# A change to a kernel

A Trainium2 kernel in raw Bass. Each change is traced through the code before it is run; then its result is given, and at the end why.

## The inputs

From the reference program:

~~~python
kernel_name = 'mk_macaron_d1_jaxref_r4_24a286'
~~~

The reference program's inputs, by name, type and shape:

~~~text
L0_attn_x: float32 [2, 2048, 256]
L0_attn_Wq: float32 [256, 256]
L0_attn_bq: float32 [256]
L0_attn_Wk: float32 [256, 256]
L0_attn_bk: float32 [256]
L0_attn_Wv: float32 [256, 256]
L0_attn_bv: float32 [256]
L0_attn_Wo: float32 [256, 256]
L0_attn_bo: float32 [256]
L0_ffn_gate_w: float32 [16, 256]
L0_ffn_Wg: float32 [16, 512, 256]
L0_ffn_Wu: float32 [16, 512, 256]
L0_ffn_Wd: float32 [16, 256, 512]
L0_ffn_Ws_g: float32 [512, 256]
L0_ffn_Ws_u: float32 [512, 256]
L0_ffn_Ws_d: float32 [256, 512]
~~~

## The kernel

This version passes the check below. Parts that the changes do not touch are left out, as marked.

~~~python
import itertools
from contextlib import ExitStack
import numpy as np
B, S, D = 2, 2048, 256
N = B * S
P = 128
NT = N // P
TPB = S // P
NQ = NT // 4
E, F = 16, 512
CAP = S * 2 // E
H, HD = 16, 16
VW = HD + 1
DC = D // P
FC = F // P
ROW = D + E
WQ = 16
# ... lines 18 to 33 left out
ROWS_RING = 4
# ... lines 35 to 38 left out
class Signal:
    def __init__(self, sem, by):
        self.sem, self.by, self.base, self.total = sem, by, 0, 0
    def part(self, ins, amount):
        ins.then_inc(self.sem, amount)
        self.total += amount
    def done(self, ins):
        self.part(ins, self.by)
# ... lines 47 to 49 left out
    def at(self, n):
        return self.sem, self.base + int(n * self.by)
    def wait(self, eng, n):
        if n > 0:
            eng.wait_ge(*self.at(n))
class Steps:
    def __init__(self, sem, names):
        self.sem, self.names, self.K = sem, names, len(names)
        self.at = {n: k for k, n in enumerate(names)}
# ... lines 59 to 63 left out
    def wait(self, eng, name, i, d=0):
        v = self.value(name, i, d)
        if isinstance(v, int) and v <= 0:
            return
        eng.wait_ge(self.sem, v)
    def done(self, ins, name):
        assert self.names[self.next] == name, (self.names[self.next], name)
        self.next = (self.next + 1) % self.K
        ins.then_inc(self.sem, 1)
# ... lines 73 to 92 left out
        self.mode, self.S, self.V, self.P, self.free = None, 0, 0, 0, 0
        self.exps, self.scored, self.valued, self.masked = [], [], [], []
        self.ended, self.begin = {}, None
        self.before, self.step = None, None
# ... lines 97 to 101 left out
        o.mode, o.S, o.V, o.P, o.free = self.mode, self.S, self.V, self.P, self.free
        o.exps, o.scored, o.valued, o.masked = list(self.exps), list(self.scored), list(self.valued), list(self.masked)
        o.ended = dict(self.ended)
        o.before, o.step = self, step
# ... lines 106 to 114 left out
        self.NU, self.NI = len(frees), len(source)
# ... lines 116 to 129 left out
        u, at = o.S, o.pe
# ... lines 131 to 147 left out
        at = max(o.pe, o.exps[self.source[i]] + self.FREED)
# ... lines 149 to 175 left out
        n.pe, n.mode, n.P, n.free = max(o.pe + self.DRAIN, o.bank[j % 2]) + self.PIECE, "P", k + 1, w
# ... lines 177 to 228 left out
class Program:
    def __init__(self, nc, ins, out):
        import concourse.bass as bass
# ... lines 232 to 238 stand in the diff
        self.x1 = dram("x_after_ffn1", [N, D])
        self.x2 = dram("x_after_attn", [N, D])
        self.table = dram("token_table", [N, ROW])
        self.qk = [dram(n, [B * H * 2 * HD, S]) for n in ("q_rows", "k_rows")]
        self.shift = dram("shift", [B * H, 2, S])
    def counter(self, name, by=1):
        if name not in self.signals:
            self.signals[name] = Signal(self.own.sem(name), by)
        return self.signals[name]
    def region(self, st, name, size):
        at = self.nc.sbuf_base + -self.nc.sbuf_base % 32
        st.sb(name, [P, size // 4])
        assert self.nc.sbuf_base == at + size
        return lambda n_, shape, dt, off=0: self.nc.alloc_sbuf_tensor_at(
            f"{name}_{n_}_{self.nc.next_id()}", shape, dt, offset=at + off)
    def settle(self, eng):
        eng.sem_inc(self.settled, 1)
    def scope(self):
# ... lines 257 to 259 left out
        st.sb = lambda name, shape, dt=self.f32: st.enter_context(nc.sbuf_tensor(tag + name, shape, dt))
        st.ps = lambda name, shape, dt=self.f32: st.enter_context(nc.psum_tensor(tag + name, shape, dt))
        st.sem = lambda name: st.enter_context(nc.semaphore(tag + name))
# ... lines 263 to 266 left out
    def load_stack(self, eng, dst, a, b, head, sem):
        tab, ds = self.head_rows(a, b), self.bass.ds
        for lo, n in ((0, 2 * HD), (2 * HD, HD)) if a == 0 else ((0, HD), (HD, 2 * HD)):
            eng.dma_start(dst[lo:lo + n, :].bitcast(self.f32), tab[0:n, ds(head - b * H, 1), :]).then_inc(sem, 16)
# ... lines 271 to 274 left out
    def load_constants(self, st):
# ... lines 276 to 281 left out
        G = P // WQ
        route = st.sb("route", [P, P + G + 8 + 1 + B * E + P])
        self.route = route
        self.spread = route[:, 0:P]
        self.own_expert = route[:, P:P + G]
        self.own_column = route[:, P + G:P + G + 8]
        self.place = route[:, P + G + 8:P + G + 9]
        self.pick = route[:, P + G + 9:P + G + 9 + B * E]
        same_expert = route[:, P + G + 9 + B * E:]
        self.same_expert = st.sb("same_expert", [P, P], self.f16)
        self.bits = st.sb("bits", [P, NBITS], self.i32)
# ... lines 293 to 295 left out
        self.token_of = st.sb("token_of", [P, TPB, E], self.f16)
        self.lead = st.sb("lead", [P, 2, 4])
        self.last_rows = st.sb("last_rows", [P, 2, CAP // P], self.i32)
# ... lines 299 to 314 left out
        self.s_ident, self.s_masks, self.s_gate = self.own.sem("ident_in"), self.own.sem("masks_in"), self.own.sem("gate_in")
        self.s_const = self.own.sem("constants")
        s_eps = self.own.sem("eps")
# ... lines 318 to 340 left out
    def make_constants(self, g):
        ALU, at = self.ALU, 3 * 2 * E
# ... lines 343 to 345 left out
        g.tensor_tensor(self.gate[:, :, at + E:at + 2 * E], self.raw_gate[:, :, :], self.gate[:, :, at:at + E].bitcast(self.f32),
                        ALU.subtract).then_inc(self.s_const, 1)
    def make_masks(self, g):
        g.wait_ge(self.s_masks, 48)
        for k, m in enumerate((self.tri, self.ones)):
# ... lines 351 to 353 left out
        for tt in range(TPB):
            m = g.tensor_scalar(self.token_of[:, tt, :], self.place.to_broadcast([P, E]), float(tt * P), None, self.ALU.add)
        m.then_inc(self.s_const, 1)
    def ffn(self, x, out, first=0, ready=0, lead=False):
        nc, ALU, ACT, AX, bass = self.nc, self.ALU, self.ACT, self.AX, self.bass
        f32, f32r, bf16 = self.f32, self.f32r, self.bf16
        J, NI, W = NQ, NQ + E, 4 * P
        KN = 6
        with self.scope() as t:
            KB = 1024
            region = lambda name, size: self.region(t, name, size)
            base = nc.sbuf_base + -nc.sbuf_base % 32
            assert base == self.stage_at
            weights_at = [region("weights0", 24 * KB)]
            raw = [t.sb("raw_g", [P, DC, F]), t.sb("raw_u", [P, DC, F])]
            assert nc.sbuf_base == base + COLUMNS_AT[0] and COLUMNS_AT[1] == COLUMNS_AT[0] + 32 * KB
            columns_at = [region(f"columns{h}", 32 * KB) for h in range(2)]
            raw.append(t.sb("raw_d", [P, FC, D]))
            assert nc.sbuf_base == base + XQ_AT
            hidden_at = region("hidden", 32 * KB)
            weights_at.append(region("weights1", 24 * KB))
            XT = [self.columns[h][:, :, :, :] for h in range(2)]
# ... lines 376 to 381 stand in the diff
            gl, hf = t.sb("gl", [P, 2, W]), t.sb("hf", [P, 2, W])
            assert nc.sbuf_base == base + EO_AT
            region("eo", 8 * KB)
            eo = self.eo
# ... lines 386 to 392 stand in the diff
            mx = t.sb("mx", [P, NT])
            cand, either, drop = (t.sb(n_, [P, 1], self.i32) for n_ in ("cand", "either", "drop"))
            warm = t.sb("warm", [1, 1])
            ge, cnt = t.sb("ge", [P, 4 * P], bf16), t.sb("cnt", [P, 1], self.f16)
            pGU = t.ps("pGU", [P, 4, W])
            pD = t.ps("pD", [P, 2, 2, D])
            pX, pC = t.ps("pX", [P, W]), t.ps("pC", [P, W])
            spare = xr[:, :, :, :].rearrange("p k q w -> p k (q w)")
# ... lines 401 to 403 left out
            lgT = spare[:, 1, NT * E:NT * E + W]
# ... lines 405 to 424 left out
            column = lambda s: s if s < J else s % 2
# ... lines 426 to 436 left out
            piece_of = lambda h: slice(0, W) if h is None else slice(h * W // 2, (h + 1) * W // 2)
# ... lines 438 to 446 left out
            s_rows = [sig(f"gathered{k}", 64) for k in range(2)]
            s_sc = [sig(f"scattered{k}", 64) for k in range(2)]
            s_lg, s_lgT = sig("pe_lg"), sig("act_lgT")
            s_LT, s_L, s_turned, s_T, s_G, s_U, s_D, s_tot, s_rpe = (sig("pe_" + n_) for n_ in
                ("LT", "L", "rows", "T", "G", "U", "D", "tot", "route"))
            s_std, s_xn, s_xh, s_ex, s_gelu, s_hh, s_wh = (sig("act_" + n_) for n_ in
                ("std", "xn", "xh", "ex", "gelu", "hh", "wh"))
            s_st6, s_mv, s_rstd, s_shift, s_xl, s_soft, s_rowed, s_mul, s_hl, s_ev, s_wl, s_wt, s_dif, s_cnt, s_v, s_go, s_hot, s_idx = (
# ... lines 455 to 460 stand in the diff
            last_banks = (pD[:, 0, 0, :], pX[:, 0:D], pD[:, 1, 0, :], pC[:, 0:D])
            own_bank = lambda q: last_banks[q if lead else (1, 3, 0, 2)[q]]
            hooks = [(1, h) for h in "cfg"] + [(s, h) for s in range(2, J + 1) for h in "abcdefg"]
            search = {at: n for n, at in enumerate(hooks[:NBITS])}
            TE = TPB * E
            G = P // WQ
            NG = E // G
# ... lines 468 to 479 stand in the diff
            fits = spare[:, 1, 0:B * TE].rearrange("p (b t e) -> p b t e", b=B, e=E)
            mine = spare[:, 1, B * TE:2 * B * TE].rearrange("p (c w g) -> p c w g", w=8, g=G)
            hot_hi = columns_at[0]("hot_hi", [P, TPB * NG, WQ, G], self.f16)
            hot_lo = columns_at[0]("hot_lo", [P, WQ, TE], self.f16, 8 * KB)
            tok = columns_at[1]("tok", [P, WQ, TE], self.f16)
# ... lines 485 to 487 left out
            p_tok = pC[:, 0:NG * WQ * G].rearrange("p (n w) -> p n w", n=NG)
# ... lines 489 to 500 left out
            def masks(v):
                v.wait_ge(*s_rpe.at(1))
                link(v, v.tensor_copy(thr[:, :, :], by_expert))
                for b in range(B):
                    tb = thr[:, b, :].unsqueeze(1).unsqueeze(1).to_broadcast([P, 4, 4, E])
                    v.tensor_tensor(by_four(gt[:, b, :, :]), scores[:, :, b, :, :], tb, ALU.is_gt)
                    m = v.tensor_tensor(by_four(eq[:, b, :, :]), scores[:, :, b, :, :], tb, ALU.is_equal)
                link(v, m)
                s_go.bump(v)
                grouped(v, eq)
# ... lines 511 to 513 left out
            def select(v):
                v.wait_ge(*s_rpe.at(3))
                for b in range(B):
                    nb = need[:, b, :].unsqueeze(1).to_broadcast([P, TPB, E])
                    m = v.tensor_tensor(fits[:, b, :, :], p_rank[:, b, :, :], nb, ALU.is_le)
                link(v, m)
                link(v, v.tensor_tensor(flat(fits), flat(fits), flat(eq), ALU.mult))
                link(v, v.tensor_tensor(flat(sel), flat(fits), flat(gt), ALU.add))
                grouped(v, sel)
                s_go.bump(v)
            def slots(v):
                v.wait_ge(*s_rpe.at(4))
                link(v, v.scalar_tensor_tensor(rank, flat(sel), -FAR, pC[:, :], ALU.mult, ALU.add))
                link(v, v.tensor_scalar(rank, rank, FAR - 1.0, None, ALU.add))
                link(v, v.tensor_scalar(quot, rank, 1.0 / WQ, 0.5 / WQ - 0.5, ALU.mult, ALU.add))
            def digits(v):
                link(v, v.tensor_scalar(quot, quot, ROUND, None, ALU.add))
                link(v, v.tensor_scalar(quot, quot, ROUND, None, ALU.subtract))
                v.tensor_copy(hi[:, :], quot)
                link(v, v.scalar_tensor_tensor(lo[:, :], quot, -float(WQ), rank, ALU.mult, ALU.add))
            def one_hot(v, hot, part, b):
                for w_ in range(WQ):
                    src = part[:, b * TE:(b + 1) * TE]
                    m = v.tensor_scalar(hot(w_), src.rearrange("p (c g) -> p c g", g=G), float(w_), None, ALU.is_equal)
                return m
            def low_digit(v, b):
                s_rpe.wait(v, 4 + b)
                m = one_hot(v, lambda w_: hot_lo[:, w_, :].rearrange("p (c g) -> p c g", g=G), lo, b)
                s_hot.done(m)
            def high_digit(v, b):
                one_hot(v, lambda w_: hot_hi[:, :, w_, :], hi, b)
            def places(v, b):
                v.wait_ge(*s_hot.at(b + 1))
                tokens = self.token_of[:, :, :].rearrange("p t e -> p (t e)").unsqueeze(1).to_broadcast([P, WQ, TE])
                s_go.done(v.tensor_tensor(tok[:, :, :], hot_lo[:, :, :], tokens, ALU.mult))
            def columns_of(v, b):
                s_rpe.wait(v, 5 + b)
                mine_ = own[:, b, :, :, :].rearrange("p n w g -> p n (w g)")
                link(v, v.tensor_copy(mine_, p_tok))
                cols = own[:, b, :, :, :].rearrange("p n w g -> p (n w) g")
                link(v, v.tensor_tensor(cols, cols, self.own_expert.unsqueeze(1).to_broadcast([P, NG * WQ, G]), ALU.mult))
                if b == B - 1:
                    s_go.bump(v)
            def rows_of(v):
                v.wait_ge(*s_rpe.at(7))
                link(v, v.tensor_tensor(mine, pC[:, :].rearrange("p (c w g) -> p c w g", w=8, g=G),
                                        self.own_column.unsqueeze(1).unsqueeze(3).to_broadcast([P, B * NG * 2, 8, G]), ALU.mult))
                link(v, v.tensor_reduce(found[:, :, :, :, :].rearrange("p b n h g -> p (b n h) g"),
                                        mine.rearrange("p c w g -> p c g w"), AX.X, ALU.add))
                for b in range(B):
                    m = v.tensor_scalar(idx[:, :, b, :].rearrange("p (n g) h -> p n h g", g=G), found[:, b, :, :, :],
# ... lines 565 to 569 left out
            def counts(t_):
                t_.wait_ge(*s_go.at(2))
                for tt in range(TPB):
                    m = t_.matmul(by_expert, self.ones[:, :], gt[:, :, tt, :], start=tt == 0, stop=tt == TPB - 1)
                s_rpe.done(m)
            def ranks(t_, mask, go):
# ... lines 576 to 580 left out
                for g in range(NTG - 1):
                    m = t_.matmul(p_rank[:, :, TG * (g + 1):, :], self.ones[:, :],
                                  in_group[:, :, g, :].unsqueeze(2).to_broadcast([P, B, TPB - TG * (g + 1), E]),
                                  start=False, stop=g == NTG - 2)
                s_rpe.done(m)
            def tokens_of(t_, b):
                s_go.wait(t_, 5 + b)
                for g in range(NG):
                    for tt in range(TPB):
                        c0 = tt * E + g * G
                        m = t_.matmul(pC[:, g * WQ * G:(g + 1) * WQ * G].rearrange("p (w g) -> p w g", g=G),
                                      hot_hi[:, tt * NG + g, :, :].rearrange("p w g -> p (w g)"), tok[:, :, c0:c0 + G],
                                      start=tt == 0, stop=tt == TPB - 1)
                s_rpe.done(m)
            def spread_rows(t_):
                t_.wait_ge(*s_go.at(7))
                s_rpe.done(t_.matmul(pC[:, :], self.spread, own[:, :, :, :, :].rearrange("p b n w g -> p (b n w g)"),
# ... lines 598 to 605 left out
            route_pe = {(R - 1, "g"): [spread_thresholds], (R, "a"): [counts], (R, "b"): [lambda t_: ranks(t_, eq, 3)],
                        (R, "e"): [lambda t_: ranks(t_, sel, 4)], (R + 1, "d"): [lambda t_: tokens_of(t_, 0)],
# ... lines 608 to 610 left out
            shared_src = [self.ins[n_].rearrange("(c p) f -> p c f", p=P) for n_ in ("WsgT", "WsuT", "WsdT")]
            expert_src = [self.ins[n_].rearrange("e (c p) f -> e p c f", p=P) for n_ in ("WgT", "WuT", "WdT")]
            def split_hi(a, k, w):
                s_wh.done(a.activation(weight(k, w, 0), raw[w][:, :, :], ACT.Copy))
            def split_lo(eng, k, w, by):
                by.done(eng.tensor_tensor(weight(k, w, 1), raw[w][:, :, :], weight(k, w, 0).bitcast(f32), ALU.subtract))
            def on_sync(sp):
                def load_x(q):
                    s_x[q].done(sp.dma_start(xq(q), xv[q]))
                def load_weight(e, w):
                    s_wl.wait(sp, 3 * (e - 1) + w + 1)
                    s_raw[w].done(sp.dma_start(raw[w][:, :, :], expert_src[w][e]))
# ... lines 623 to 628 stand in the diff
                    if lead and q == 4:
                        self.load_masks(sp)
                for w in range(3):
# ... lines 632 to 642 left out
                with nc.allow_non_contiguous_dma(reason="64-byte rows"):
                    for b in range(B):
                        for j in range(4):
                            s_scores.part(sp.dma_start(self.table[:, D:ROW].rearrange("(b j t p) e -> b j p t e", b=B, t=4, p=P)[b][j],
# ... lines 647 to 651 left out
                load_weight(1, 0)
                load_residual(6)
                load_residual(7)
# ... lines 655 to 662 stand in the diff
                    for k in range(2):
                        s_so[k].wait(sp, J // 2 + 1)
                    for q in range(2):
                        self.counter(f"proj_x_lead{q}", 16).done(sp.dma_start(self.lead_x[q][:, :, :], ov[q]))
                    s_D.wait(sp, 2 * (NI - 1))
                    for k in range(S // W):
                        part = slice(k * W, (k + 1) * W)
                        self.counter("proj_trig" if k else "proj_trig_first", 16).done(sp.dma_start(self.trig[:, :, part], self.ins["c_rope"][:, :, part]))
# ... lines 671 to 674 left out
            def on_tensor(t_):
                def turn_x(q):
# ... lines 677 to 682 left out
                    s_xh.wait(t_, 2 * left(q))
                    if ready and left(q) <= 2:
                        t_.wait_ge(*self.lowered[left(q) - 1])
                    else:
                        s_xl.wait(t_, lowered(left(q)))
# ... lines 688 to 691 left out
                def logits(q):
                    if ready and q < 2:
                        t_.wait_ge(*self.lowered[q])
                    else:
                        t_.wait_ge(*s_xl.at(lowered(q + 1)))
# ... lines 697 to 701 left out
                    for c in range(DC):
                        for h in range(2):
                            m = t_.matmul(pL(b), self.gate[:, c, (3 - r) * 2 * E:(3 - r) * 2 * E + P], XT[h][:, q, c, :],
# ... lines 705 to 719 left out
                def gu(s, f, hook={}, h=None):
                    i = s - 1
                    n, k, col = number(s, f, h), slot(i), column(i)
                    if f == 0:
                        s_xl.wait(t_, lowered(max(i + 1, J)))
# ... lines 725 to 729 left out
                    if mixed(i):
                        cuts = [(slot(J + e), piece_of(r)) for r, (e, b) in enumerate(parts(i))]
                    for w, (ps, user, by) in enumerate(((pG, s_gelu, s_G), (pU, s_mul, s_U))):
                        user.wait(t_, n - 1)
                        for (k, cut), c in itertools.product(cuts, range(DC)):
                            cols = slice(f * P, (f + 1) * P)
                            m = self.product3(t_, ps(f % 2)[:, cut], weight(k, w, 0)[:, c, cols], weight(k, w, 1)[:, c, cols],
                                              XT[0][:, col, c, cut], XT[1][:, col, c, cut], c == 0, c == DC - 1)
# ... lines 738 to 801 left out
                    t_.wait_ge(*s_hl.at(4 * d + 2 * FC))
                    last_row(d, 2, range(FC - 1, FC))
                    last_row(d, 3, range(FC))
# ... lines 805 to 812 stand in the diff
                if lead:
                    t_.wait_ge(self.s_ident, 16)
                for q in range(J + 2):
# ... lines 816 to 840 left out
                turn(J, 0)
                turn(J, 1)
                down(J + 1, 1)
                for s in range(J + 1, NI + (2 if lead else 0)):
                    if s <= NI:
                        gu(s, 0)
                        if lead and s == NI:
# ... lines 848 to 856 stand in the diff
                        down(s, 0)
                        down(s, 1)
                    if s <= NI:
# ... lines 860 to 867 left out
            def on_scalar(a):
# ... lines 869 to 883 left out
                                         scale=rstd[:, n % 2, j:j + 1])
                    s_xn.done(m)
                def columns(q):
# ... lines 887 to 892 stand in the diff
                        s_T.wait(a, 2 * (item - J) + c + 1)
                        s_xh.done(a.activation(XT[0][:, column(item), c, :], turned(c), ACT.Copy))
                def logits_out(b):
                    a.wait_ge(*s_L.at((J // B) * (b + 1)))
                    s_lg.wait(a, b)
                    s_lgT.done(a.activation(lgT, pL(b), ACT.Copy))
                def exps(b):
                    a.wait_ge(*s_dif.at(b + 1))
                    tiles = slice(b * TPB, (b + 1) * TPB)
                    s_ex.done(a.activation(ex[:, tiles, :], dif[:, tiles, :], ACT.Exp))
                def hidden(s, f, h=None):
# ... lines 904 to 911 left out
                    s_hh.done(a.activation(hT[0][:, i % 2, f, cut], hf[:, f % 2, cut], ACT.Copy))
                def split(item, w):
# ... lines 914 to 918 left out
                    elif slot(item) >= 2:
                        s_U.wait(a, 4 * J)
                    elif w < 2:
                        s_U.wait(a, 4 * (item - 1))
# ... lines 923 to 951 left out
                for s in range(1, NI + 1):
# ... lines 953 to 957 left out
                    if s == J + 1:
                        gathered(J)
# ... lines 960 to 963 left out
                    if lead and s == NI:
# ... lines 965 to 967 left out
                        s_wh.done(a.activation(self.lead_w[0][:, :, :], self.qkv_raw[:, :, :], ACT.Copy))
                    hidden(s, 1)
                    if lead and s == NI - 2:
                        split(s, 2)
                        split(s + 1, 0)
# ... lines 973 to 979 stand in the diff
                        split(s + 1, 0)
                        split(s + 1, 1)
                    if lead and s == NI - 2:
# ... lines 983 to 995 left out
            def on_vector(v):
# ... lines 997 to 1027 left out
                def low_columns(q):
                    for c in range(DC):
                        v.wait_ge(*s_xh.at(2 * q + c + 1))
                        s_xl.done(v.tensor_tensor(XT[1][:, q, c, :], pT(q, c), XT[0][:, q, c, :].bitcast(f32), ALU.subtract))
                def softmax_in(b):
                    ts = slice(b * TPB, (b + 1) * TPB)
# ... lines 1034 to 1036 left out
                    s_dif.done(v.tensor_tensor(dif[:, ts, :], lg[:, ts, :], mx[:, ts].unsqueeze(2).to_broadcast([P, TPB, E]),
                                               ALU.subtract))
                def softmax_out(b):
                    ts = slice(b * TPB, (b + 1) * TPB)
# ... lines 1041 to 1053 left out
                def side(s, h):
                    n = search.get((s, h))
                    if n is not None:
# ... lines 1057 to 1060 left out
                        with nc.allow_low_precision(reason="counts up to 512"):
                            s_cnt.done(v.tensor_scalar(ge[:, :], rows[:, :, :].rearrange("p j k -> p (j k)"), cand[:, :].bitcast(f32),
# ... lines 1063 to 1069 left out
                def mul(s, f, h=None):
                    n, cut = number(s, f, h), piece_of(h)
                    v.wait_ge(*s_gelu.at(n + 1))
                    v.wait_ge(*s_U.at(n + 1))
                    s_hh.wait(v, n - 1)
                    s_hl.wait(v, n - 1)
                    s_mul.done(v.tensor_tensor(hf[:, f % 2, cut], gl[:, f % 2, cut], pU(f % 2)[:, cut], ALU.mult))
                def low(s, f, h=None):
                    i = s - 1
# ... lines 1079 to 1084 stand in the diff
                        s_xl.done(v.tensor_tensor(XT[1][:, column(item), c, :], turned(c),
                                                  XT[0][:, column(item), c, :].bitcast(f32), ALU.subtract))
                def evacuate(s, h):
# ... lines 1088 to 1104 left out
                def evacuate_last(d, rows=range(4)):
# ... lines 1106 to 1108 left out
                    for q in rows:
# ... lines 1110 to 1127 left out
                def gate_weights(item):
                    s_ev.wait(v, 2 * (item - 1))
                    by_weight = xr[:, item % 2, :, :].rearrange("p q w -> p w q")
                    if mixed(item):
                        for h, (e, b) in enumerate(parts(item)):
# ... lines 1133 to 1156 left out
                def last_steps(s):
# ... lines 1158 to 1164 left out
                    if s == NI:
# ... lines 1166 to 1169 left out
                        s_wl.done(v.tensor_tensor(self.lead_w[1][:, :, :], self.qkv_raw[:, :, :], self.lead_w[0][:, :, :].bitcast(f32),
                                                  ALU.subtract))
# ... lines 1172 to 1175 left out
                    if s < NI:
                        low(s, 0)
                    low(s, 1)
# ... lines 1179 to 1185 stand in the diff
                        evacuate(s, 1)
                        gate_weights(s)
                        if s < NI - 1:
# ... lines 1189 to 1225 left out
                for s in range(1, J + 1):
                    side(s, "b")
                    mul(s, 0)
                    if s == 1:
                        v.wait_ge(*s_turned.at(1))
                        s_rowed.done(v.tensor_copy(rows[:, :, :], pX[:, :].rearrange("p (j k) -> p j k", k=P)))
# ... lines 1232 to 1264 left out
                gathered(J)
# ... lines 1266 to 1271 left out
                for s in range(J + 1, NI + 2):
# ... lines 1273 to 1278 left out
                        continue
                    split(s, 0)
                    mul(s, 0)
# ... lines 1282 to 1288 stand in the diff
                        evacuate(s, 1)
                    gate_weights(s)
                    split(s, 2)
                    mul(s, 2)
                    mul(s, 3)
                    low(s, 2)
                    low(s, 3)
            def on_gpsimd(g):
# ... lines 1297 to 1308 stand in the diff
                        for n_ in range(2):
                            s_so[n_].wait(g, J // 2)
                    elif item == NI - 1:
                        for n_ in range(2):
                            s_so[n_].wait(g, J // 2 + 1)
                    else:
                        s_sc[1 - k].wait(g, (e - 1) // 2 + 1)
                    for q in range(4):
# ... lines 1317 to 1330 left out
                        else:
                            s_sc[k].part(sent, 16)
                def split_shared(w):
# ... lines 1334 to 1337 left out
                    for half in range(2):
                        part = slice(half * n, (half + 1) * n)
                        m = g.tensor_tensor(weight(1, w, 1)[:, part, :], raw[w][:, part, :], weight(1, w, 0)[:, part, :].bitcast(f32),
                                            ALU.subtract)
# ... lines 1342 to 1367 left out
                            s_stored[k].wait(g, kept[k])
                        gather(J)
                        gather(J + 1)
# ... lines 1371 to 1378 stand in the diff
        f32, f32r, bf16, sig = self.f32, self.f32r, self.bf16, self.counter
        J, W, KS = NQ, 4 * P, ROWS_RING
        with self.scope() as t:
            w = self.lead_w
            assert nc.sbuf_base + -nc.sbuf_base % 32 == self.stage_at + TRIG_AT
            self.region(t, "trig", 2 * S * 4)
            trig = self.trig
            turn_pair = t.sb("turn_pair", [P, 2, 4, W])
            turn_last = t.sb("turns", [P, 4, W])
# ... lines 1388 to 1393 left out
            std, rstd, shift = (t.sb(n_, [P, 2, 4]) for n_ in ("std", "rstd", "shift"))
            xT = [self.sk_at(f"xT{h}", [P, 2, DC, W], f32r, (16 + 8 * h) * 1024) for h in range(2)]
            turns = [turn_pair[:, 0, :, :], turn_pair[:, 1, :, :], turn_last[:, :, :]]
            both = self.rows_at("halves", [P, KS, 2, 2, W], f32r)
            half = [both[:, :, h, :, :] for h in range(2)]
            squares = t.sb("squares", [P, 6, W], bf16)
# ... lines 1400 to 1402 left out
            pX = t.ps("pX", [P, DC, W])
            pQ = t.ps("pQ", [P, 3, W])
            pV = t.ps("pV", [P, 2, 2, D])
            pN = t.ps("pN", [P, W])
# ... lines 1407 to 1416 left out
            s_T, s_Q, s_V, s_N, s_tt = (sig("proj_pe_" + n_) for n_ in ("T", "Q", "V", "N", "top"))
            s_std, s_xn, s_xh, s_sq, s_hi, s_ve = (sig("proj_act_" + n_) for n_ in ("std", "xn", "xh", "sq", "hi", "v"))
            s_set, s_st6, s_mv, s_rstd, s_shift, s_xl, s_turn, s_norm, s_top, s_flag = (
                sig("proj_dve_" + n_) for n_ in ("set", "stats", "mv", "rstd", "shift", "xl", "turn", "norm", "top", "flag"))
            s_y, s_lo = (sig("proj_pool_" + n_) for n_ in ("y", "lo"))
# ... lines 1422 to 1430 left out
            def on_sync(sp):
                def load(q):
                    if q == 3:
                        s_T.wait(sp, 2)
# ... lines 1435 to 1439 left out
                def store(n):
# ... lines 1441 to 1448 left out
                    self.s_rows[n % KS].done(sp.dma_start(dst[:, :, cc * W:(cc + 1) * W], from_))
# ... lines 1450 to 1452 left out
                for q in range(J):
# ... lines 1454 to 1459 left out
                    for half_ in range(2):
# ... lines 1461 to 1467 left out
                        for hh, at in enumerate(REST_AFTER):
                            if at == (q, half_):
                                self.load_head(sp, 0, hh, slice(S // 2, S), self.s_rest)
            def on_tensor(t_):
                def turn(q):
                    t_.wait_ge(*s_xn.at(q + 1))
                    for c in range(DC):
                        s_xl.wait(t_, 2 * (q - 1) + c + 1)
                        for j in range(4):
                            m = t_.transpose(pX[:, c, j * P:(j + 1) * P], xn[:, q % 2, j, c * P:(c + 1) * P], self.ident[:, :])
                        s_T.done(m)
                def rows(n):
                    q, k = n // 4, n % 4
                    t_.wait_ge(*s_xl.at(2 * (q + 1)))
# ... lines 1482 to 1488 left out
                def first_rows():
                    cols = slice(0, P)
                    for c in range(DC):
                        t_.wait_ge(*s_xh.at(c + 1))
                        for h in range(2):
                            t_.matmul(pQ[:, 0, :], w[h][:, c, cols], xT[0][:, 0, c, :], start=(c, h) == (0, 0), stop=False)
                    for c in range(DC):
                        t_.wait_ge(*s_xl.at(c + 1))
                        m = t_.matmul(pQ[:, 0, :], w[0][:, c, cols], xT[1][:, 0, c, :], start=False, stop=c == DC - 1)
                    s_Q.done(m)
                def values(q, halves=range(2)):
                    for r in halves:
# ... lines 1501 to 1515 left out
                for c in range(DC):
                    for j in range(4):
                        m = t_.transpose(pX[:, c, j * P:(j + 1) * P], self.lead_x[0][:, j, c * P:(c + 1) * P], self.ident[:, :])
                    s_T.done(m)
                t_.wait_ge(*s_set.at(2))
                for q in range(J):
                    if q == 0:
                        first_rows()
                    else:
                        rows(4 * q)
                    rows(4 * q + 1)
                    if q >= 1:
                        norms(q - 1)
                    else:
                        rows(2)
                    if q + 1 < J:
                        turn(q + 1)
                    if q >= 1:
                        rows(4 * q + 2)
                    rows(4 * q + 3)
# ... lines 1536 to 1544 left out
            def on_scalar(a):
# ... lines 1546 to 1549 left out
                def normalize(q):
                    s_shift.wait(a, q)
                    s_T.wait(a, 2 * (q - 1))
# ... lines 1553 to 1556 left out
                def columns(q):
                    s_V.wait(a, 2 * (q - 1))
                    for c in range(DC):
                        a.wait_ge(*s_T.at(2 * q + c + 1))
# ... lines 1561 to 1566 left out
                def high(n):
                    a.wait_ge(*(s_y.at(n + 1) if n < 2 * J - 1 else s_last_y.at(1)))
                    self.s_rows[n % KS].wait(a, n // KS)
# ... lines 1570 to 1605 left out
            def on_vector(v):
# ... lines 1607 to 1631 left out
                def low_columns(q):
                    for c in range(DC):
                        v.wait_ge(*s_xh.at(2 * q + c + 1))
# ... lines 1635 to 1731 left out
    def exact_shift(self):
        nc, ALU, ACT, bass, AX = self.nc, self.ALU, self.ACT, self.bass, self.AX
        KR, NEG = 3 * HD, -1e30
        OFF = S - P
        with self.scope() as t:
# ... lines 1737 to 1741 left out
            halves = t.sb("halves", [TPB, 2, P], self.f32r)
# ... lines 1743 to 1748 left out
            s_ld, s_st, s_go = self.own.sem("load"), self.own.sem("store"), self.own.sem("go")
            s_mask, s_ident, s_again = self.own.sem("mask"), self.own.sem("ident"), self.own.sem("again")
# ... lines 1751 to 1760 left out
            def on_sync(sp):
                def run(sp):
                    sp.wait_ge(*self.s_kept.at(2 * NQ))
                    sp.wait_ge(*self.s_last.at(2 * NQ - self.POOL_LOW))
                    for n in range(ROWS_RING):
                        self.s_rows[n].wait(sp, self.stored(2 * NQ, n))
                    for pair in range(2):
                        self.s_ld[0][pair].wait(sp, 1)
                    def head(b, h):
# ... lines 1770 to 1772 left out
                        dve_h.wait(sp, "lo", h)
                        sp.dma_start(self.shift.rearrange("h c (t p) -> h t c p", p=P)[h],
                                     halves[:, :, :].bitcast(self.f32)).then_inc(s_st, 16)
# ... lines 1776 to 1790 left out
            def on_vector(v):
                def run(v):
# ... lines 1793 to 1796 left out
                    def head(b, h):
# ... lines 1798 to 1808 left out
                        dve_h.done(v.tensor_scalar(halves[:, 0, :], pM[:, 0:P], -1.0, None, ALU.mult), "hi")
                        dve_h.wait(v, "hi", h)
# ... lines 1811 to 1816 left out
            def on_tensor(t_):
                def run(t_):
                    t_.wait_ge(s_mask, 2)
                    t_.wait_ge(s_ident, 1)
                    def head(b, h):
                        with t_.Fori(0, TPB) as q:
                            dve_t.wait(t_, "query", h * TPB + q)
# ... lines 1824 to 1829 left out
                        dve_t.wait(t_, "max", h * TPB + (TPB - 1))
# ... lines 1831 to 1835 left out
    def load_head(self, sp, g, hh, cols, loaded):
        k, pair, base = g % 2, hh // 2, 64 * (hh % 2)
        if hh == 0:
            for n in range(ROWS_RING):
                self.s_rows[n].wait(sp, self.stored(2 * NQ // B if g < 4 else 2 * NQ, n))
# ... lines 1841 to 1848 left out
        at = 64 * (hh % 2) + 3 * HD
# ... lines 1850 to 1852 left out
    def attention(self, x, out):
        nc, ALU, ACT, bass = self.nc, self.ALU, self.ACT, self.bass
        f32, f32r, sig = self.f32, self.f32r, self.counter
        NG, GH = B * H // 4, 4
        QB = S // 512
        KR = 3 * HD + 2
# ... lines 1859 to 1862 left out
        with self.scope() as t:
# ... lines 1864 to 1964 left out
            s_LT, s_xh, s_xl = sig("pe_LT"), sig("act_xh"), sig("dve_xl")
# ... lines 1966 to 1983 left out
            def on_sync(sp):
# ... lines 1985 to 1996 left out
                for n in range(ROWS_RING):
                    self.s_rows[n].wait(sp, self.stored(2 * NQ, n))
# ... lines 1999 to 2015 left out
                for w in range(NW):
# ... lines 2017 to 2022 left out
                    if w == ahead_at:
                        sp.wait_ge(*s_S.at(over[NG - 2] + 1))
# ... lines 2025 to 2034 left out
            def on_tensor(t_):
                def operands(j, kt, h, e, lo):
                    g, qb = blocks[j]
                    rows = slice(64 * e, 64 * e + KR)
# ... lines 2039 to 2090 left out
                def project(m_, c, r):
                    t_.wait_ge(*s_wh.at(2))
                    k, n_ = split_no[m_, c], place[m_, c, r]
# ... lines 2094 to 2097 left out
                    else:
                        s_free.wait(t_, n_)
# ... lines 2100 to 2137 left out
                for q in range(2):
                    t_.wait_ge(*s_xh.at(DC * (q + 1)))
# ... lines 2140 to 2186 left out
            def on_vector(v):
                blocks_of = lambda a_: a_.rearrange("p (k d) -> p k d", d=2 * HD)
                flat = lambda a_: a_.rearrange("p k d -> p (k d)")
                def turn(j, part=slice(0, 512)):
                    v.wait_ge(*s_O.at(final[j] + 1))
                    s_y.wait(v, j)
                    s_copy.done(v.transpose(tO[:, part], pO[:, j % 2, part]))
                def heads_of(j, part=slice(0, 16), again=0):
                    g, qb = blocks[j]
                    c = (g % GB) // 2
                    if j == 0:
                        for k in range(ROWS_RING):
                            self.s_rows[k].wait(v, self.stored(2 * NQ, k))
# ... lines 2200 to 2297 left out
                def low_columns(q):
                    for c in range(DC):
                        v.wait_ge(*s_xh.at(2 * q + c + 1))
# ... lines 2301 to 2305 left out
        sig = self.counter
# ... lines 2307 to 2351 left out
        prog.own, prog.signals = st, {}
# ... lines 2353 to 2390 left out
def kernel(**inputs):
# ... lines 2392 to 2396 left out
    ins = {n: nc.dram_tensor(n, a.shape, mybir.dt.from_np(a.dtype), kind="ExternalInput").ap()
# ... lines 2398 to 2402 left out
~~~

## The check

Each version is built for the chip and then run in the instruction-level simulator with its race detector on. The run must end, and the outputs must be finite and agree with the reference within bounds. A version can fail by a data race, a semaphore race, a deadlock, NaN or inf, wrong values, a read of memory that it has not written, or a refusal by the build. The simulator fills memory that was never written with NaN and refuses most reads of bytes that still belong to an earlier tile. The race detector takes semaphore waits and drains, with what follows from them, as order. Queue order serves between TensorE's matmuls and transposes, except in the row-tile case below; on another engine it does not order a compute instruction's write after an earlier compute instruction's read, whatever the distance. It also counts as data races, when nothing orders them, two engines on one PSUM bank and 32-partition quadrant, reads included; two matmuls from different row tiles of one tiling mode into one bank and quadrant; and two Pool instructions in which different Q7 cores both read or both write the same 16 partitions, the cores being counted from each operand's start partition. A wait on an engine's compute instruction covers its earlier compute instructions. Most reads of SBUF or PSUM bytes last written under another tensor's name are refused, padding included.

## Change 1, to the kernel above

~~~diff
--- before.py
+++ after.py
@@ -232,7 +232,7 @@
         from concourse import mybir
         self.nc, self.bass, self.ins, self.out = nc, bass, ins, out
         self.f32, self.f32r = mybir.dt.float32, mybir.dt.float32r
-        self.bf16, self.f16, self.i32 = mybir.dt.bfloat16, mybir.dt.float16, mybir.dt.int32
+        self.bf16, self.f16, self.i32, self.u16 = mybir.dt.bfloat16, mybir.dt.float16, mybir.dt.int32, mybir.dt.uint16
         self.ACT, self.ALU, self.AX = mybir.ActivationFunctionType, mybir.AluOpType, mybir.AxisListType
         def dram(name, shape):
             return nc.dram_tensor(name, shape, self.f32, kind="Internal").ap()
@@ -376,6 +376,7 @@
             wts = [weights_at[k]("wts", [P, 6, DC * F], f32r) for k in range(2)]
             if lead:
                 wts += [columns_at[h]("wts", [P, 6, DC * F], f32r, 8 * KB) for h in range(2)]
+            joined = columns_at[1]("joined", [P, 2, DC, W], f32)
             xn_all = weights_at[0]("xn", [P, KN, 4, D], f32)
             hT = [hidden_at(f"hT{h}", [P, 2, FC, W], f32r, 16 * KB * h) for h in range(2)]
             xq_all = hidden_at("xq", [P, J, 4, D], f32)
@@ -386,7 +387,10 @@
             xr = t.sb("xr", [P, 2, 4, ROW])
             wt = t.sb("wt", [P, 2, 4])
             scores = t.sb("scores", [P, 4, B, 4, E])
-            rows = t.sb("rows", [P, 4, P])
+            routing_at = region("routing", 10 * KB)
+            rows = routing_at("rows", [P, 4, P], f32)
+            planes = routing_at("planes", [P, 4, 2 * D], self.u16)
+            turned_planes = routing_at("turned_planes", [P, 2, DC, W], self.u16, 4 * KB)
             idx = t.sb("idx", [P, E, B, CAP // P], self.i32)
             st6, mv = t.sb("st6", [P, 2, 4, 6]), t.sb("mv", [P, 2, 4, 2])
             std, rstd, shift = (t.sb(n_, [P, 2, 4]) for n_ in ("std", "rstd", "shift"))
@@ -455,6 +459,7 @@
                 sig("dve_" + n_) for n_ in ("stats", "mv", "rstd", "shift", "xl", "soft", "rows", "mul", "hl", "ev", "wl", "wt",
                                             "dif", "cnt", "route", "go", "hot", "idx"))
             s_wls, s_whs = sig("pool_wl"), sig("pool_wh")
+            s_planes, s_planes_turned, s_joined = sig("planes"), sig("planes_turned", 64), sig("act_joined")
             lowered = lambda n: 2 * n - (4 if ready else 0)
             left = lambda q: q - 2 if ready and q < 5 else q - 1
             s_Dq, s_evq = sig("pe_last_D"), sig("dve_last_ev")
@@ -468,12 +473,12 @@
             FAR, ROUND = 4096.0, float(3 << 22)
             diag = t.sb("diag", [P, B * E])
             thr, need = t.sb("thr", [P, B, E]), t.sb("need", [P, B, E])
-            gt, eq, sel = (t.sb(n_, [P, B, TPB, E], bf16) for n_ in ("gt", "eq", "sel"))
+            gt, eq, sel = (routing_at(n_, [P, B, TPB, E], bf16, (2 + k) * KB) for k, n_ in enumerate(("gt", "eq", "sel")))
             TG = 4
             NTG = TPB // TG
             in_group = t.sb("in_group", [P, B, NTG, E], bf16)
-            hi, lo = t.sb("hi", [P, B * TE], bf16), t.sb("lo", [P, B * TE], bf16)
-            own = t.sb("own", [P, B, NG, WQ, G])
+            hi, lo = (routing_at(n_, [P, B * TE], bf16, (5 + k) * KB) for k, n_ in enumerate(("hi", "lo")))
+            own = routing_at("own", [P, B, NG, WQ, G], f32, 7 * KB)
             found = t.sb("found", [P, B, NG, 2, G])
             best = t.sb("best", [P, 1], self.i32)
             rank, quot = spare[:, 0, 0:B * TE], spare[:, 0, B * TE:2 * B * TE]
@@ -623,6 +628,13 @@
                 def load_residual(d):
                     s_so[d % 2].wait(sp, d // 2)
                     s_res[d % 2].done(sp.dma_start(eo[:, d % 2, :, :], xv[d]))
+                def turn_planes(item):
+                    s_planes.wait(sp, item - J)
+                    s_joined.wait(sp, DC * (item - J - 1))
+                    for q in range(4):
+                        s_planes_turned.part(sp.dma_start_transpose(
+                            turned_planes[:, :, :, q * P:(q + 1) * P].rearrange("p h c t -> p (h c) t"),
+                            planes[:, q, :]), 16)
                 for q in range(J):
                     if q >= first and not ready:
                         load_x(q)
@@ -655,8 +667,10 @@
                 load_weight(1, 1)
                 load_weight(1, 2)
                 for e in range(2, E):
+                    turn_planes(J + e - 1)
                     for w in range(3):
                         load_weight(e, w)
+                turn_planes(NI - 1)
                 if lead:
                     self.load_projection_weights(sp)
                     s_wl.wait(sp, 3 * E)
@@ -805,8 +819,6 @@
                 def turn(item, c):
                     if c == 0:
                         s_rows[item % 2].wait(t_, (item - J) // 2 + 1)
-                    if item > J:
-                        s_xl.wait(t_, lowered(item - 1) + c + 1)
                     for q in range(4):
                         m = t_.transpose(turned(c)[:, q * P:(q + 1) * P], xr[:, item % 2, q, c * P:(c + 1) * P], self.ident[:, :])
                     s_T.done(m)
@@ -848,9 +860,6 @@
                             down(s, 0)
                             down(s, 1)
                         gu(s, 1)
-                    if s < NI:
-                        turn(s, 0)
-                        turn(s, 1)
                     if s > NI:
                         last_down(NI - 1)
                     elif s > J + 1 and not (lead and s == NI):
@@ -887,6 +896,15 @@
                     a.wait_ge(*s_LT.at(q + 1))
                     for c in range(DC):
                         s_xh.done(a.activation(XT[0][:, q, c, :], pT(q, c), ACT.Copy))
+                def join_planes(item):
+                    n, col = item - J, column(item)
+                    s_planes_turned.wait(a, n)
+                    s_U.wait(a, 4 * (item - 1))
+                    for c in range(DC):
+                        s_joined.done(a.activation(joined[:, col, c, :].bitcast(self.u16).rearrange("p (t h) -> p t h", h=2),
+                                                   turned_planes[:, :, c, :].rearrange("p h t -> p t h"), ACT.Copy))
+                    s_joined.wait(a, DC * n)
+                    s_xh.part(a.activation(XT[0][:, col, :, :], joined[:, col, :, :], ACT.Copy), DC)
                 def gathered(item):
                     s_U.wait(a, 4 * (item - 1))
                     for c in range(DC):
@@ -973,7 +991,7 @@
                     if J - 3 <= s < J:
                         split(J, s - J + 3)
                     if J < s < NI:
-                        gathered(s)
+                        join_planes(s)
                     if J < s < NI - (2 if lead else 0):
                         split(s, 2)
                     if lead and s == NI - 3:
@@ -1079,6 +1097,11 @@
                     n, cut = number(s, f, h), piece_of(h)
                     v.wait_ge(*s_hh.at(n + 1))
                     s_hl.done(v.tensor_tensor(hT[1][:, i % 2, f, cut], hf[:, f % 2, cut], hT[0][:, i % 2, f, cut].bitcast(f32), ALU.subtract))
+                def lower(item):
+                    col = column(item)
+                    v.wait_ge(*s_xh.at(2 * (item + 1)))
+                    s_xl.part(v.tensor_tensor(XT[1][:, col, :, :], joined[:, col, :, :], XT[0][:, col, :, :].bitcast(f32),
+                                              ALU.subtract), DC)
                 def gathered(item):
                     for c in range(DC):
                         v.wait_ge(*s_xh.at(2 * item + c + 1))
@@ -1179,7 +1202,7 @@
                     if s == NI - 2:
                         split(s + 1, 0)
                     if s < NI:
-                        gathered(s)
+                        lower(s)
                         if s < NI - 1:
                             split(s if s == NI - 3 else s + 1, 1)
                         evacuate(s, 0)
@@ -1282,7 +1305,7 @@
                     mul(s, 1)
                     low(s, 0)
                     low(s, 1)
-                    gathered(s)
+                    lower(s)
                     split(s, 1)
                     if s > J + 1:
                         evacuate(s, 0)
@@ -1297,12 +1320,19 @@
                 def gather(item):
                     k, e = item % 2, item - J
                     if e >= 2:
-                        s_T.wait(g, 2 * (e - 1))
+                        if e == 2:
+                            s_T.wait(g, DC)
+                        s_planes.wait(g, e - 2)
                         s_wt.wait(g, e - 1)
                     self.settle(g)
                     for q in range(4):
                         s_rows[k].part(g.indirect_dma_start(xr[:, k, q, :], None, self.table[:, :],
                                                             bass.IndirectOffsetOnAxis(place_of(item, q), 0)), 16)
+                def part_planes(item):
+                    s_rows[item % 2].wait(g, (item - J) // 2 + 1)
+                    s_planes_turned.wait(g, item - J - 1)
+                    halves = xr[:, item % 2, :, 0:D].bitcast(self.u16).rearrange("p q (d h) -> p q h d", h=2)
+                    s_planes.done(g.tensor_copy(planes[:, :, :].rearrange("p q (h d) -> p q h d", h=2), halves))
                 def scatter(item):
                     k, e = item % 2, item - J
                     if e == 0:
@@ -1371,8 +1401,12 @@
                 for s in range(J + 1, NI + 1 if lead else NI + 2):
                     if J + 1 < s + 1 < NI and s > J:
                         gather(s + 1)
+                    if s == J + 1:
+                        part_planes(s)
                     if s > J + 1:
                         scatter(s - 2)
+                    if s + 1 < NI:
+                        part_planes(s + 1)
         return {"sync": on_sync, "tensor": on_tensor, "scalar": on_scalar, "vector": on_vector, "gpsimd": on_gpsimd}
     def projections(self, st, x):
         nc, ALU, ACT, bass, AX = self.nc, self.ALU, self.ACT, self.bass, self.AX
~~~

### Trace

1. Diff order.
   - `u16` added.
   - `joined` [P,2,DC,W] f32 at `columns_at[1]` offset 0, 8 KB.
   - `routing` region, 10 KB: `rows`, `planes`, `turned_planes`; later `gt/eq/sel`, `hi/lo`, `own` move into it.
   - Signals `s_planes`, `s_planes_turned` (by 64), `s_joined`.
   - Sync: `turn_planes` before each expert's loads from e=2, and once for NI-1.
   - Tensor: `turn` for items above J removed, with its `s_rows` and `s_xl` waits.
   - Scalar: `join_planes` replaces `gathered(s)` in the loop.
   - Vector: `lower(s)` replaces `gathered(s)`.
   - Pool: `gather` waits changed, `part_planes` added.

2. Sizes. J=8, NI=24, DC=2, W=512, G=8, NG=2. `planes` 4·512·2 = 4096 B at 0. `turned_planes` 2·2·512·2 = 4096 B at 4 KB. `rows` 2 KB at 0, `gt/eq/sel` 1 KB each at 2, 3, 4 KB, `hi/lo` 1 KB each at 5, 6 KB, `own` 2·2·16·8·4 = 2 KB at 7 KB, ending at 9 KB. All fit 10 KB, and the routing tensors do not overlap each other. They took 9 KB before, so growth is 1 KB; the SBUF total cannot be formed from the printed lines.

3. Is the routing data dead when `planes` is written? `part_planes(9)` waits for `s_rows[1]`, the gather of item 9, whose indices come from `rows_of`, which waits `s_rpe.at(7)`. The tensor reads of `gt`, `eq`, `sel`, `own` and the vector reads of `rows`, `hi`, `lo` precede that signal or the index write. Sync writes `turned_planes` only after `s_planes`. Ordered.

4. Layout of the transpose. `planes[:, q, :]` holds (h d), so column k·128+p has k = 2h+c. Output view `(h c) t` over strides DC·W and W merges legally, giving `turned_planes[p,h,c,q·128+t]`. `joined...bitcast(u16)` split "(t h)" takes h=0 as the low half, matching `(d h)` in `halves`. A u16 value through fp32 is exact below 2^24. The f32 bits are rebuilt correctly.

5. Legality. Transpose is 2-byte, from SP, into SBUF, 128 partitions, 32-byte aligned; the Trainium skill requires HWDGE, a 2-byte dtype and no second transposing stream. All four sit on SP, and no other transpose is printed. Pool copies SBUF to SBUF, with three free dims. Scalar writes u16 into SBUF, where the PSUM narrow-write rule does not apply.

6. `joined` aliases `XT[1]` columns 0 and 1. `lower` reads `joined[:, col]` and writes `XT[1][:, col]` at identical addresses, one element onto itself. Each name is read after its own write: scalar writes `joined`, scalar and vector read `joined`, vector writes `XT[1]`, tensor reads `XT[1]`. The item-8 columns still go through `XT[1]` by `gathered(J)`. The lead `wts` in that region start at 8 KB, past `joined`. `tok` also sits there, but is consumed before the indices exist.

7. Overwriting a column. `join_planes(9)` waits `s_U` 32, items 0 to 7; column 1 last held item 1 and `tok`. `join_planes(10)` waits 36, so item 8 in column 0 is finished. `join_planes(23)` waits 88, items through 21, same column 1. Those U matmuls waited on `s_xl`, which covers the vector's in-place write and, through `s_xh`, scalar's own earlier read. Closed.

8. Scalar's own read after write: `s_joined.wait(a, DC * n)`, with n=1 giving 2 after two `done`s; at item 23, 30. The f32 copy then reads finished bytes. `s_xh.part(..., DC)` adds 2, so the total is 2(item+1), equal to what `lower` awaits: 20 for item 9, 48 for item 23. `s_xl` likewise reaches 2(item+1), what `gu` awaits through `lowered`. The Trainium skill's summary says compute semaphores go by 1, while `then_inc(self.sem, amount)` takes any amount. Whether 2 on a compute instruction is refused is not decided by printed code, so a residual risk remains.

9. Reuse of `planes` and `turned_planes`. `part_planes(10)` waits `s_planes_turned` 64, all four transposes landed, before overwriting. `turn_planes(10)` waits `s_planes` 2 and `s_joined` 2, so scalar has read `turned_planes`. Can item 10's increments meet scalar's wait for 64? They are issued only after scalar joined item 9, so no. At item 23 the values are 15·64 and `s_joined` 28 before it; consistent.

10. Reuse of `xr`. `gather(10)` (e=2) waits `s_T` 2, item 8 turned, and `s_wt` 1. `gather(11)` waits `s_planes` 1, the Pool copy of item 9, and `s_wt` 2. The last, `gather(23)`, waits `s_planes` 13, item 21. The removed tensor reads need no other guard.

11. Removed block. The `s_xl` wait protected the PSUM of `turned(c)`; after item 8 that PSUM is next touched by the last-down banks `pX`, `pC`. `gathered(8)` reads have long finished, since `gu(9)` awaits `s_xl` 18 (`lowered` applied). A left-out line could still await `s_T` above 2; none is printed.

12. Deadlock, start. Pool at s=9: `gather(10)`, `part_planes(9)`, `part_planes(10)`. `gather(10)` needs `s_wt` 1, item 8's gate weights, whose call falls in left-out vector lines; the step pattern `gate_weights(s)` at step s places item 8 before the loop. Sync at e=2 turns item 9, then loads expert 2; at e=3 it turns item 10. Vector and scalar at step 9 need only item 9.

13. Middle, item m. `turn_planes(m)` follows `load_weight(m-8,2)`, which awaits the low split of item m-1, done in step m-1. `part_planes(m)` follows `scatter(m-3)` on Pool, which needs the evacuation in vector step m-1. `lower(m)` is in step m. All dependencies point backward. In the other direction, loads of expert e wait on `turn_planes(7+e)`, needing scalar's join of item 6+e in step 6+e; the splits of item 8+e come at step 7+e or later.

14. Tail, lead. Step 22: scalar `split(23,0)` precedes `join_planes(22)`, and vector `split(23,0)` precedes `lower(22)`. The load of expert 15 waits `turn_planes(22)`, which needs `part_planes(22)` from Pool step 21 and `s_joined` 26, the join of item 21. Neither depends on step 22. `turn_planes(23)` awaits `s_wl` 45 through the load before it, the split of item 22, w=2; scalar does its half at step 22, and vector's half lies in left-out lines but is needed before step 23's work. No cycle appears.

15. Weighing. The riskiest new access is the in-place reuse of `XT[1]` as `joined`; it closes on `s_U.wait(a, 4 * (item - 1))` and `v.wait_ge(*s_xh.at(2 * (item + 1)))`. Transposed bytes close on `s_planes_turned.wait(a, n)`. What remains is unseen: SBUF total, the builder's view of the transposed 3-D destination, shifted addresses across phases. No printed line fails, so the forecast is a pass.

Verdict before the run: it passes the check (chance of passing: 75 in 100).

### Result

The version passed the check. It also gave the right result on a Trainium2 chip.

## Why change 1 passed

A near version produced NaN or inf:

~~~text
NonfiniteError: routing_planes_114_115 has 131 nan elements, 0.19989013671875%
~~~

From that version to this one:

~~~diff
--- before.py
+++ after.py
@@ -634,6 +634,6 @@
                     for q in range(4):
                         s_planes_turned.part(sp.dma_start_transpose(
-                            turned_planes[:, :, :, q * P:(q + 1) * P].rearrange("p h c t -> p (h c) t").bitcast(bf16),
-                            planes[:, q, :].bitcast(bf16)), 16)
+                            turned_planes[:, :, :, q * P:(q + 1) * P].rearrange("p h c t -> p (h c) t"),
+                            planes[:, q, :]), 16)
                 for q in range(J):
                     if q >= first and not ready:
~~~

The gathered fp32 rows are cut into 16-bit halves, and a low half is arbitrary mantissa bits, not a number. The easiest break is the dtype under which those halves move. Here `planes` and `turned_planes` are `self.u16`, and the DMA takes `planes[:, q, :]` and the `turned_planes` view with no cast, so every bit pattern is a finite integer. Scalar then copies u16 to u16; ScalarE computes in FP32 internally, where integers up to 65535 are exact. `joined` is read as fp32 only once both halves are in place.

The near version added `.bitcast(bf16)` to both DMA operands. Read as bf16, a half with exponent bits all ones and a nonzero mantissa is a NaN. The message names `routing_planes_114_115`, the DMA's source, with 131 NaNs at 0.19989%, hence 65536 elements: one `planes[:, q, :]` of 128 by 512. Half of these, 32768, are low halves; uniform bits would give about 128·127/128 = 127 NaNs. So the count fits valid data seen under the wrong type. The message names only the tensor and the count; that values are tested under the operand's access dtype follows from the diff, in which only the two casts differ. Order closes on `s_planes.wait(sp, item - J)`, `s_planes_turned.wait(a, n)` and `s_joined.wait(a, DC * n)`. What the near version does on a chip: not run.

The trace in hindsight. Step 4 comes nearest to deciding it: the (h c) layout and the exact u16 copy give back the fp32 bits. Step 5 tests the transpose's dtype for width only and never asks whether 16-bit halves read as a float could be NaN, which is the near version's failure. Recounted: 9 KB of routing tensors before, `s_xh` 20 and 48, `s_joined` 28 before item 23's transposes, and `s_wl` 45 all hold. The `s_xl` counts that steps 8 and 11 give for `gu` are those without `ready`; with it `lowered` takes off 4. The pass settles for the build and simulator the doubts on the SBUF total, the transposed destination view and compute increments of 2. Steps 6, 11, 12 and 14 rest partly on left-out lines: where `self.columns` lies, `turned`, the first `gate_weights` call and vector's split.

To carry over. When fp32 data is cut into 16-bit halves for a DMA transpose, check the dtype of each operand that carries them: under this checker a bf16 view of raw halves can contain NaN where a uint16 view cannot. Also check that the copy that rejoins them is exact for 16-bit integers.
